# A change to a kernel

A Trainium2 kernel in raw Bass. Each change is traced through the code before it is run; then its result is given, and at the end why.

## The inputs

From the reference program:

~~~python
kernel_name = 'mk_early_fusion_d1_tok_img1024_r4_4831ce'
~~~

The reference program's inputs, by name, type and shape:

~~~text
x: float32 [16, 3, 96, 96]
txt: float32 [16, 32, 256]
L0_tok_cls_token: float32 [1, 1, 256]
L0_tok_cls_pos_embedding: float32 [1, 1, 256]
L0_tok_ln1_g: float32 [768]
L0_tok_ln1_b: float32 [768]
L0_tok_W: float32 [768, 256]
L0_tok_bias: float32 [256]
L0_tok_ln2_g: float32 [256]
L0_tok_ln2_b: float32 [256]
L0_attn_wq: float32 [256, 256]
L0_attn_wk: float32 [256, 256]
L0_attn_wv: float32 [256, 256]
L0_ffn_shared_up: float32 [1, 256, 1024]
L0_ffn_shared_down: float32 [1, 1024, 256]
L0_ffn_routed_up: float32 [8, 256, 1024]
L0_ffn_routed_down: float32 [8, 1024, 256]
L0_ffn_router_w: float32 [256, 8]
~~~

## The kernel

This version passes the check below. Parts that the changes do not touch are left out, as marked.

~~~python
from contextlib import ExitStack
import concourse.bass as bass
from concourse import mybir
F32 = mybir.dt.float32
F32R = mybir.dt.float32r
I32 = mybir.dt.int32
U32 = mybir.dt.uint32
ALU = mybir.AluOpType
ACT = mybir.ActivationFunctionType
AX = mybir.AxisListType
P = 128
NB, NPATCH, NTXT, D, F, NE = 16, 36, 32, 256, 1024, 8
SEQ = 1 + NPATCH + NTXT
T = NB * SEQ
PATCH = 768
EPS = 1e-5
KD = D // P
KF = F // P
TOK = 96
NTOK = NB * NPATCH // TOK
KP = PATCH // P
GB = 4
NG = NB // GB
GT = GB * SEQ
QSCALE = 1.0 / 16.0
NT = -(-T // P)
TPAD = NT * P
ROWS = [min(P, T - P * i) for i in range(NT)]
NBUF_FLAT = 3
LAG = 3
SG = 3
NSG = NT // SG
SN = SG * P
TILES = (2 * T - 1) // P + NE
XW = D + 5
C_TOK, C_EXP, C_GATE = D, D + 1, D + 3
CAP = -(-T // P)
RING = 3
EW = 2 * KD * F
UPW = KD * F
NX = NE + 1
S_VALID, S_RANK, S_THR, S_TILE = 0, NT, NT + NE, NT + NE + CAP
S_TOK = S_TILE + TILES
S_ONE = S_TOK + NT + 1
NSMALL = S_ONE + NE
def fusion_layer(nc, patches, txt, cls_token, cls_pos, ln1_gb, tok_w, tok_bias, ln2_g, ln2_b,
# ... lines 47 to 50 left out
    def sb(name, shape, dt=F32, where=ctx, side="left"):
        return where.enter_context(nc.sbuf_tensor(name, shape, dt, side=side))
    def sem(name):
        return ctx.enter_context(nc.semaphore(name))
    img_d = nc.dram_tensor("img_tokens", [NB * NPATCH, D], F32).ap()
    h2_d = nc.dram_tensor("h_after_attention", [T, D], F32).ap()
    slots_d = nc.dram_tensor("slots", [TILES * P, XW], F32).ap()
    with ctx:
# ... lines 59 to 71 left out
        rsm = sb("rsm", [P, 8, NT])
        rtab = sb("rtab", [P, 4, NE])
        rpick = sb("rpick", [P, 2, NT * NE])
        rsel = sb("rsel", [P, (NT + 1) * NE])
# ... lines 76 to 79 left out
        ekeep = sb("ekeep", [1, 2, TILES])
        ytab = sb("ytab", [1, 2, TILES])
        additions = sb("additions", [1, TILES], I32)
        tend_int = sb("tend_int", [1, NE], I32)
# ... lines 84 to 91 left out
        ring0 = early.enter_context(nc.sbuf_tensor("ring0", [P, 2 * EW], F32))
# ... lines 93 to 128 left out
        ring = sb("ring", [P, RING, 2, EW], F32R)
# ... lines 130 to 137 left out
        ps = ctx.enter_context(nc.psum_tensor("ps", [P, 8, 512], F32))
# ... lines 139 to 174 left out
        ffn_done, y_ready, y_out = sem("ffn_done"), sem("y_ready"), sem("y_out")
# ... lines 176 to 178 left out
        def flat_tiles_after(g):
            return [i for i in range(NT) if needs[i] == g]
# ... lines 181 to 184 left out
        def run_steps(eng, step):
            for s in range(-1, 3):
                step(s, s % 2, first=True, x=s >= 0, tr=s >= 0)
            pairs = (TILES - 2 - 3) // 2
            with eng.Fori(0, pairs) as i:
                for c in range(2):
                    step(2 * i + (3 + c), (3 + c) % 2)
            for s in range(3 + 2 * pairs, TILES + 1):
                step(s, s % 2, x=s + 2 < TILES, up=s + 1 < TILES, tr=s < TILES)
        @block.sync
        def _(sp):
            def load_patches(i0, i1):
                for i in range(i0, i1):
                    sp.dma_start(xp[:, i, :], patches[TOK * i:TOK * (i + 1), :]).then_inc(patches_in[i], 16)
# ... lines 199 to 210 left out
                sp.dma_start(wqk[:, n, :, :], w.rearrange("(k p) d -> p k d", p=P)).then_inc(attn_w_in, 16)
            sp.dma_start(wvs[:, :, :], wv.rearrange("(k p) d -> p k d", p=P)).then_inc(attn_w_in, 16)
            sp.dma_start(rope[:, :, :], c_rope).then_inc(rope_in, 16)
            sp.dma_start(small[:, :], c_small).then_inc(consts_in, 16)
            sp.dma_start(rw[:, :, :], router_w.rearrange("(k p) e -> p k e", p=P)).then_inc(router_in, 16)
            sp.wait_ge(cls_ready, 1)
            sp.dma_start(h[0:1, :, :], clsr[0:1, 2:3, :].to_broadcast([1, NB, D])).then_inc(text_in, 16)
            g = 0
            for i in range(NTOK):
                sp.wait_ge(t_done, i + 1)
                sp.dma_start(img_d[TOK * i:TOK * (i + 1), :], tt[:, i % 3, :]).then_inc(img_out[i], 16)
                while g < NG and NPATCH * GB * (g + 1) <= TOK * (i + 1):
                    for j in range(i + 1):
                        sp.wait_ge(img_out[j], 16)
                    sp.dma_start(h[1:1 + NPATCH, GB * g:GB * (g + 1), :],
                                 img_d[NPATCH * GB * g:NPATCH * GB * (g + 1), :].rearrange("(b s) d -> s b d", s=NPATCH)
                                 ).then_inc(h_in[g], 16)
                    g += 1
            sp.wait_ge(empty_row, 1)
            sp.dma_start(slots_d.rearrange("(t p) w -> p t w", p=P),
                         gact[:, 0:1, 0:XW].to_broadcast([P, TILES, XW])).then_inc(slots_init, 16)
            sp.dma_start(out[T:T + P, :], gact[:, 0, 0:D]).then_inc(slots_init, 16)
            for g in range(NG):
                sp.wait_ge(a_h2, g + 1)
                sp.dma_start(h2_d[GT * g:GT * (g + 1), :].rearrange("(b s) d -> s b d", s=SEQ),
                             h[:, GB * g:GB * (g + 1), :]).then_inc(h2_out[g], 16)
                sp.wait_ge(h2_out[g], 16)
                for i in flat_tiles_after(g + 1):
                    if i >= NBUF_FLAT:
                        sp.wait_ge(f_base, i - NBUF_FLAT + 1)
                        sp.wait_ge(f_normed, i - NBUF_FLAT + 1)
                    n = i % NBUF_FLAT
                    sp.dma_start(h2f[0:ROWS[i], n, :], h2_d[P * i:P * i + ROWS[i], :]).then_inc(f_in[n], 16)
            for q in range(NSG - 1):
                sp.wait_ge(s_base, SG * (q + 1))
                sp.dma_start(out[SN * q:SN * (q + 1), :].rearrange("(i p) d -> p i d", p=P),
                             base[:, SG * q:SG * (q + 1), :]).then_inc(base_out, 16)
            sp.wait_ge(slots_out, 16 * 2 * NT)
            for t in range(2):
                sp.dma_start(xg[:, t, :], slots_d[P * t:P * (t + 1), :]).then_inc(x_in[t], 16)
            with sp.Fori(0, (TILES - 3) // 2) as i:
                for c in range(2):
                    sp.wait_ge(x_tr, 2 * i + (1 + c))
                    sp.wait_ge(x_meta, 2 * i + (1 + c))
                    sp.dma_start(xg[:, c, :], slots_d[bass.ds(2 * P * i + P * (2 + c), P), :]).then_inc(x_in[c], 16)
            t = TILES - 1
            sp.wait_ge(x_tr, t - 1)
            sp.wait_ge(x_meta, t - 1)
            sp.dma_start(xg[:, t % 2, :], slots_d[P * t:P * (t + 1), :]).then_inc(x_in[t % 2], 16)
            sp.wait_ge(y_out, 16 * TILES)
        @block.gpsimd
        def _(pool):
            link_count = [0]
            def link(ins):
                link_count[0] += 1
                ins.then_inc(s_pool, 1)
                pool.wait_ge(s_pool, link_count[0])
            def load_weights(n):
                if n < 2 * NX:
                    if n >= 2:
                        pool.wait_ge(w_free, n - 1)
                    pool.dma_start(stage[:, n % 2, :], (w_up, w_dn)[n % 2][n // 2, :, :]).then_inc(w_in[n % 2], 16)
            def tiles_before(x):
                return pool.value_load(tend_int[0:1, x - 1:x], min_val=0, max_val=TILES)
            def split(x, part, c0, c1):
                pool.wait_ge(w_in[part], 16 * (x + 1))
                hi, lo = (ring[:, x % RING, v, UPW * part + c0:UPW * part + c1] for v in range(2))
                link(nc.gpsimd.tensor_scalar(hi, stage[:, part, c0:c1], 1.0, 0.0, ALU.mult, ALU.add))
                return nc.gpsimd.tensor_tensor(lo, stage[:, part, c0:c1], hi.bitcast(F32), ALU.subtract)
            def turn_done(x):
                pool.wait_ge(w_free, 2 * x + 2)
                pool.sem_inc(w_ready, 4)
            def prepare_half(x, part):
                if x > RING and part == 0:
                    pool.wait_ge(ffn_done, tiles_before(x - RING) + 1)
                    pool.sem_inc(slot_free, 1)
                elif x == RING and part == 0:
                    pool.wait_ge(ffn_done, 1)
                split(x, part, 0, UPW).then_inc(w_free, 1)
                if part == 1:
                    turn_done(x)
                load_weights(2 * x + part + 2)
            link(nc.gpsimd.memset(half_neg[:, :], -0.5))
            pool.sem_inc(half_ready, 1)
            nc.gpsimd.memset(hT_n[:, :, :, T:TPAD].bitcast(F32), 0.0).then_inc(pads, 1)
            def root(o, i, n, done):
                nc.gpsimd.tensor_tensor(o, i, half_neg[0:n, 0:o.shape[-1]], ALU.pow).then_inc(done, 1)
            def attention_root(g):
                pool.wait_ge(a_stats, g + 1)
                root(ars[:, g, :], amv[:, g, :, 1], SEQ, a_rstd)
            for k in range(NTOK + 4):
                if k < NTOK:
                    pool.wait_ge(t_stats, k + 1)
                    root(trs[:, k:k + 1], tmv[:, k, 1:2], TOK, t_rstd)
                if k == 3:
                    pool.wait_ge(tok_vec_in, 48)
                    pool.wait_ge(pe_in, 16)
                    link(nc.gpsimd.tensor_tensor(pe[:, :, :], pe[:, :, :],
                                                 vecs[:, 2:3, :].to_broadcast([TOK, NTOK, D]), ALU.add))
                    pool.wait_ge(cls_in, 32)
                    nc.gpsimd.tensor_tensor(clsr[:, 2, :], clsr[:, 0, :], clsr[:, 1, :], ALU.add).then_inc(cls_ready, 1)
                if k == NTOK + 3:
                    attention_root(1)
                i = k - 4
                if 0 <= i < NTOK:
                    pool.wait_ge(t_norm2, i + 1)
                    o = tt[:, i % 3, :]
                    link(nc.gpsimd.tensor_tensor(o, o, vecs[:, 1, :], ALU.mult))
                    nc.gpsimd.tensor_tensor(o, o, pe[:, i, :], ALU.add).then_inc(t_done, 1)
                if k == NTOK + 1:
                    attention_root(0)
                i = k - 3
                if 0 <= i < NTOK:
                    pool.wait_ge(t_stats2, i + 1)
                    root(trs[:, NTOK + i:NTOK + i + 1], tmv[:, NTOK + i, 1:2], TOK, t_rstd2)
                if k in (6, 7):
                    load_weights(k - 6)
            def attention_sin(g):
                if g == 0:
                    pool.wait_ge(rope_in, 16)
                if g >= 1:
                    pool.wait_ge(a_rope, g)
                for n in (1, 0) if g >= 1 else (1,):
                    pool.wait_ge(a_qks, 2 * g + 2 - n)
                    nc.gpsimd.tensor_tensor(
                        qsin[:, n, :, :].rearrange("p w (b s) -> p (w b) s", b=GB),
                        qks[:, n, :, :].rearrange("p w (b s) -> p (w b) s", b=GB),
                        rope[:, 1:2, :].to_broadcast([P, 2 * GB, SEQ]), ALU.mult).then_inc(a_sin, 1 if g >= 1 else 2)
            def flat_roots(g):
                for i in flat_tiles_after(g):
                    pool.wait_ge(f_stats, i + 1)
                    root(rs2[0:ROWS[i], i:i + 1], mv2[0:ROWS[i], i, 1:2], ROWS[i], f_rstd)
            def flat_bases(g):
                for i in flat_tiles_after(g):
                    pool.wait_ge(f_normed, i + 1)
                    r = ROWS[i]
                    nc.gpsimd.tensor_tensor(base[0:r, i, :], h2f[0:r, i % NBUF_FLAT, :], hx[0:r, i, 0:D],
                                            ALU.add).then_inc(f_base, 1)
            def shared_piece(n):
                part = n // 2
                last = split(0, part, UPW // 2 * (n % 2), UPW // 2 * (n % 2 + 1))
                if n % 2:
                    last.then_inc(w_free, 1)
                    if n == 3:
                        turn_done(0)
                    load_weights(part + 2)
            attention_root(2)
            attention_sin(0)
            pool.wait_ge(a_w, 1)
            pool.wait_ge(t_mm, NTOK)
            shared_piece(0)
            attention_root(3)
            for g in range(NG):
                if g + 1 < NG:
                    attention_sin(g + 1)
                if g < NG - 2:
                    shared_piece(g + 1)
                flat_roots(g)
                if g == NG - 2:
                    shared_piece(g + 1)
                flat_bases(g)
            pool.wait_ge(a_h2, NG)
            for g in range(NG):
                pool.wait_ge(h2_out[g], 16)
            split(1, 0, 0, UPW // 2)
            flat_roots(NG)
            split(1, 0, UPW // 2, UPW).then_inc(w_free, 1)
            load_weights(4)
            flat_bases(NG)
            prepare_half(1, 1)
            pool.wait_ge(slots_init, 32)
            pool.wait_ge(r_slots, 1)
            for i in range(NT):
                for k in range(2):
                    pool.indirect_dma_start(
                        slots_d, bass.IndirectOffsetOnAxis(ap=slot_i[0:ROWS[i], k, i:i + 1].bitcast(U32), axis=0),
                        hx[0:ROWS[i], i, :], None).then_inc(slots_out, 16)
            for x in range(2, NX):
                for part in range(2):
                    prepare_half(x, part)
            pool.wait_ge(base_out, 16 * (NSG + 1))
            pool.wait_ge(r_additions, 1)
            for t in range(TILES):
                if t >= 1:
                    pool.wait_ge(y_out, pool.value_load(additions[0:1, t:t + 1], min_val=16, max_val=16 * TILES))
                    pool.sem_inc(rows_free, 1)
                pool.wait_ge(y_ready, t + 1)
                pool.indirect_dma_start(out, bass.IndirectOffsetOnAxis(ap=dest[:, t:t + 1].bitcast(U32), axis=0),
                                        y_all[:, t, :], None, compute_op=ALU.add).then_inc(y_out, 16)
        @block.scalar
        def _(act):
            act.dma_start(mats[:, :, :], c_mats).then_inc(first_in, 16)
            act.dma_start(lngb[:, :, :], ln1_gb).then_inc(first_in, 16)
            act.wait_ge(half_ready, 1)
            nc.scalar.activation(warm[:, :], half_neg[:, 0:1], ACT.Identity)
            act.wait_ge(first_in, 32)
            for i in range(NTOK):
                act.wait_ge(t_tr, i + 1)
                if i >= 2:
                    act.wait_ge(t_mm, i - 1)
                for c in range(KP):
                    last = nc.scalar.activation(xT[:, i % 2, c, :],
                                                ps[:, 2 * (i % 2) + c // 3, TOK * (c % 3):TOK * (c % 3 + 1)],
                                                ACT.Identity, bias=lngb[:, 1, c:c + 1], scale=lngb[:, 0, c:c + 1])
                last.then_inc(t_aff, 1)
            def attention_norm(g):
                act.wait_ge(a_rstd, g + 1)
                act.wait_ge(a_norm_in, g + 1)
                if g >= 1:
                    act.wait_ge(a_tr, g)
                for b in range(GB):
                    last = nc.scalar.activation(hn[:, b, :], h[:, GB * g + b, :], ACT.Identity,
                                                bias=anb[:, g, b:b + 1], scale=ars[:, g, b:b + 1])
                last.then_inc(a_normed, 1)
            def attention_copy(g):
                act.wait_ge(a_tr, g + 1)
                if g >= 2:
                    act.wait_ge(a_v, g - 1)
                nc.scalar.activation(hT[:, g % 2, 0, :, :], ps[:, 0:2, 0:GT], ACT.Copy).then_inc(a_hT, 1)
            def attention_halves(g):
                act.wait_ge(a_qk, g + 1)
                if g >= 1:
                    act.wait_ge(a_sin, 2 * g)
                    act.wait_ge(a_rope, g)
                for n in (1, 0):
                    nc.scalar.activation(qks[:, n, :, :], ps[:, 2 + 2 * n:4 + 2 * n, 0:GT], ACT.Copy).then_inc(a_qks, 1)
            def attention_values(g):
                act.wait_ge(a_v, g + 1)
                if g >= 2:
                    act.wait_ge(a_pv, g - 1)
                nc.scalar.activation(vv[:, g % 2, :, :].rearrange("p (a b) d -> p a (b d)", a=2),
                                     ps[0:SEQ, 6:8, :], ACT.Copy).then_inc(a_vs, 1)
            def attention_exp(g):
                act.wait_ge(a_sub, g + 1)
                if g >= 1:
                    act.wait_ge(a_pT, g)
                nc.scalar.activation(pr[:, :, :], sc[:, :, :], ACT.Exp, scale=QSCALE).then_inc(a_exp, 1)
            def flat_high(tiles):
                for i in tiles:
                    act.wait_ge(f_tr, i + 1)
                    nc.scalar.activation(hT_n[:, 0, :, P * i:P * i + ROWS[i]],
                                         ps[:, flat_bank[i], 0:KD * P].rearrange("p (k t) -> p k t", k=KD)[:, :, 0:ROWS[i]],
                                         ACT.Copy).then_inc(f_hi, 1)
            attention_norm(0)
            attention_copy(0)
            attention_norm(1)
            attention_halves(0)
            attention_values(0)
            attention_copy(1)
            attention_norm(2)
            for g in range(NG):
                if g == NG - 1:
                    flat_high(flat_tiles_after(g - 1))
                attention_exp(g)
                if g + 1 < NG:
                    attention_halves(g + 1)
                if g + 2 < NG:
                    attention_copy(g + 2)
                if g + 1 < NG:
                    attention_values(g + 1)
                    flat_high(flat_tiles_after(g - 1))
                if g + 3 < NG:
                    attention_norm(g + 3)
            def shared_act(n0, n1):
                for n in range(n0, n1):
                    act.wait_ge(s_up, n + 1)
                    if n >= 2:
                        act.wait_ge(s_lo, n - 1)
                    nc.scalar.activation(gact[:, n % 2, :], ps[:, up_bank[n % 2], 0:SN], ACT.Gelu).then_inc(s_act, 1)
            act.wait_ge(slots_init, 32)
            def logits_copy(q):
                act.wait_ge(l_turned, q + 1)
                nc.scalar.activation(lturn[:, SN * q:SN * (q + 1)], ps[0:NE, 7, 0:SN], ACT.Copy).then_inc(l_taken, 1)
            shared_act(0, 5)
            flat_high(flat_tiles_after(NG - 1))
            logits_copy(0)
            shared_act(5, 6)
            flat_high(flat_tiles_after(NG)[:-1])
            logits_copy(1)
            flat_high(flat_tiles_after(NG)[-1:])
            shared_act(6, KF)
            logits_copy(2)
            act.wait_ge(r_sub, 1)
            nc.scalar.activation(rout[:, 1, :], rout[:, 0, :], ACT.Exp).then_inc(r_exp, 1)
            shared_act(KF, NSG * KF)
            def x_high(s, c, first=False):
                act.wait_ge(x_tr, s + 3)
                if not (first and s < 0):
                    act.wait_ge(e_up, 2 * s + 2)
                nc.scalar.activation(xgT[:, c, 0, :, :], ps[:, 4, 0:KD * P].rearrange("p (k t) -> p k t", k=KD),
                                     ACT.Copy).then_inc(x_hi, 1)
            for s in (-2, -1):
                x_high(s, s % 2, first=True)
            act.wait_ge(s_base, NT)
            i = SG * (NSG - 1)
            act.dma_start(out[P * i:P * (NT - 1), :].rearrange("(i p) d -> p i d", p=P),
                          base[:, i:NT - 1, :]).then_inc(base_out, 16)
            act.dma_start(out[P * (NT - 1):T, :], base[0:ROWS[-1], NT - 1, :]).then_inc(base_out, 16)
            def step(s, c, first=False, x=True, up=True, tr=True):
                if x:
                    x_high(s, c, first)
                if up:
                    if not (first and s < 1):
                        act.wait_ge(e_tr, 2 * s)
                    for half in range(2):
                        act.wait_ge(e_up, 2 * s + (3 + half))
                        nc.scalar.activation(hg[:, 1 - c, 512 * half:512 * (half + 1)], ps[:, hidden_bank + half, :],
                                             ACT.Gelu).then_inc(e_act, 1)
                if tr:
                    if not (first and s < 2):
                        act.wait_ge(ffn_done, s)
                    for half in range(2):
                        act.wait_ge(e_tr, 2 * s + (1 + half))
                        nc.scalar.activation(hgT[:, c, 0, 4 * half:4 * half + 4, :],
                                             ps[:, turned_bank + half, :].rearrange("p (k t) -> p k t", k=4),
                                             ACT.Copy).then_inc(e_hi, 1)
            run_steps(act, step)
        @block.tensor
        def _(te):
            def transpose(o, i, n):
                return nc.tensor.transpose(o, i, ident[0:n, 0:n])
            def ring_place(turn):
                return nc.s_assert_within(turn % 4, 0, RING - 1,
                                          skip_runtime_bounds_check_because="eplace is made of a place in the ring")
            te.wait_ge(first_in, 32)
            def tok_transposes(i):
                te.wait_ge(t_normed, i + 1)
                if i >= 2:
                    te.wait_ge(t_aff, i - 1)
                for c in range(KP):
                    last = transpose(ps[:, 2 * (i % 2) + c // 3, TOK * (c % 3):TOK * (c % 3 + 1)],
                                     xp[:, i, P * c:P * (c + 1)], TOK)
                last.then_inc(t_tr, 1)
            def tok_product(i):
                te.wait_ge(t_aff, i + 1)
                if i >= 2:
                    te.wait_ge(t_stats2, i - 1)
                for c in range(KP):
                    last = nc.tensor.matmul(ps[0:TOK, 4 + i % 2, 0:D], xT[:, i % 2, c, :], tw[:, c, :],
                                            start=c == 0, stop=c == KP - 1)
                last.then_inc(t_mm, 1)
            tok_transposes(0)
            te.wait_ge(tok_w_in, 16)
            for i in range(NTOK):
                if i + 1 < NTOK:
                    tok_transposes(i + 1)
                tok_product(i)
            def attention_transposes(g):
                te.wait_ge(a_normed, g + 1)
                if g >= 1:
                    te.wait_ge(a_low, g)
                if g >= 3:
                    te.wait_ge(a_h2, g - 2)
                for b in range(GB):
                    for c in range(KD):
                        last = transpose(ps[:, c, SEQ * b:SEQ * (b + 1)], hn[:, b, P * c:P * (c + 1)], SEQ)
                last.then_inc(a_tr, 1)
# ... lines 568 to 580 left out
            def attention_v(g):
                if g >= 1:
                    te.wait_ge(a_sub, g)
                    te.wait_ge(a_pTs, g)
                for b in (2, 3, 0, 1):
                    last = split_product(ps[0:SEQ, 6 + b // 2, D * (b % 2):D * (b % 2 + 1)],
                                         [([hT[:, g % 2, v, c, SEQ * b:SEQ * (b + 1)] for v in range(2)],
                                           [wv2[:, v, c, :] for v in range(2)]) for c in range(KD)])
                last.then_inc(a_v, 1)
            def attention_scores(g):
                te.wait_ge(a_rope, g + 1)
                te.wait_ge(a_vs, g + 1)
                for b in range(GB):
                    for c in range(KD):
                        last = nc.tensor.matmul(ps[0:SEQ, 7, SEQ * b:SEQ * (b + 1)], qk[:, c, 0, SEQ * b:SEQ * (b + 1)],
                                                qk[:, c, 1, SEQ * b:SEQ * (b + 1)], start=c == 0, stop=c == KD - 1)
                last.then_inc(a_scores, 1)
            def attention_probs(g):
                te.wait_ge(a_exp, g + 1)
                for b in range(GB):
                    last = transpose(ps[0:SEQ, 6, SEQ * b:SEQ * (b + 1)], pr[:, b, :], SEQ)
                last.then_inc(a_pT, 1)
            def attention_out(g):
                te.wait_ge(a_pTs, g + 1)
                te.wait_ge(a_low, min(g + 3, NG))
                for b in range(GB):
                    last = nc.tensor.matmul(ps[0:SEQ, b // 2, D * (b % 2):D * (b % 2 + 1)], prT[:, b, :],
                                            vv[:, g % 2, b, :], start=True, stop=True)
                last.then_inc(a_pv, 1)
# ... lines 610 to 622 left out
            def x_transposes(s, c, first=False):
                te.wait_ge(x_in[c], 8 * s + (32 - 8 * c))
                if not (first and s < -1):
                    te.wait_ge(x_lo, s + 2)
                for k in range(KD):
                    last = transpose(ps[:, 4, P * k:P * (k + 1)], xg[:, c, P * k:P * (k + 1)], P)
                last.then_inc(x_tr, 1)
            def x_transposes(s, c, first=False):
                te.wait_ge(x_in[c], 8 * s + (32 - 8 * c))
                if not (first and s < -1):
                    te.wait_ge(x_lo, s + 2)
                for k in range(KD):
                    last = transpose(ps[:, 4, P * k:P * (k + 1)], xg[:, c, P * k:P * (k + 1)], P)
                last.then_inc(x_tr, 1)
            def split_product(o, pairs):
                for n, (a, b) in enumerate(pairs):
                    nc.tensor.matmul(o, a[0], b[0], start=n == 0, stop=False)
                    nc.tensor.matmul(o, a[0], b[1], start=False, stop=False)
                    last = nc.tensor.matmul(o, a[1], b[0], start=False, stop=n == len(pairs) - 1)
                return last
            def router(q):
                te.wait_ge(a_sub, NG)
                te.wait_ge(rws_ready, 1)
                te.wait_ge(f_lo, SG * (q + 1))
                if q >= 1:
                    te.wait_ge(l_taken, q)
                split_product(ps[0:NE, 7, 0:SN],
                              [([rws[:, v, c, :] for v in range(2)],
                                [hT_n[:, v, c, SN * q:SN * (q + 1)] for v in range(2)])
                               for c in range(KD)]).then_inc(l_turned, 1)
            def router_turn():
                te.wait_ge(l_taken, NSG)
                for i in range(NT):
                    last = transpose(ps[:, 7, SN + NE * i:SN + NE * (i + 1)], lturn[:, P * i:P * (i + 1)], NE)
                last.then_inc(logits, 1)
            def shared_up(n0, n1):
                for n in range(n0, n1):
                    q, f = n // KF, n % KF
                    te.wait_ge(f_lo, SG * (q + 1))
                    if n >= 2:
                        te.wait_ge(s_act, n - 1)
                    split_product(ps[:, up_bank[n % 2], 0:SN],
                                  [([ring[:, 0, v, F * c + P * f:F * c + P * (f + 1)] for v in range(2)],
                                    [hT_n[:, v, c, SN * q:SN * (q + 1)] for v in range(2)]) for c in range(KD)]
                                  ).then_inc(s_up, 1)
# ... lines 668 to 682 left out
            def shared_steps(n0, n1):
                for n in range(n0, n1):
                    shared_up(n, n + 1)
                    shared_down(n - LAG, n - LAG + 1)
# ... lines 687 to 728 left out
            te.wait_ge(r_tiles, 1)
            first_turn = te.value_load(eplace[0:1, 0:1], min_val=4, max_val=4 * NX + RING)
            for n in range(NSG * KF - LAG, NSG * KF):
                shared_down(n, n + 1)
# ... lines 733 to 736 left out
            def step(s, c, first=False, x=True, up=True, tr=True):
                if x:
                    x_transposes(s, c, first)
                if up:
                    te.wait_ge(x_lo, s + 2)
                    if first and s == -1:
                        turn = first_turn
                    else:
                        turn = te.value_load(eplace[0:1, bass.ds(s + 1, 1)], min_val=4, max_val=4 * NX + RING)
                    te.wait_ge(w_ready, turn + 1)
                    place = ring_place(turn)
                    w = ring[:, bass.ds(place, 1), :, :].rearrange("p a v n -> p (a v) n")
                    for half in range(2):
                        if not (first and s < 0):
                            te.wait_ge(e_act, 2 * s + (1 + half))
                        split_product(ps[:, hidden_bank + half, :],
                                      [([xgT[:, 1 - c, v, k, :] for v in range(2)],
                                        [w[:, v, F * k + 512 * half:F * k + 512 * (half + 1)] for v in range(2)])
                                       for k in range(KD)]).then_inc(e_up, 1)
                if tr:
                    if first and s == 0:
                        te.wait_ge(s_base, NT)
                    for half in range(2):
                        te.wait_ge(e_act, 2 * s + (1 + half))
                        if not (first and s < 1):
                            te.wait_ge(e_lo, 2 * s + (half - 1))
                        for k in range(4):
                            f = 4 * half + k
                            last = transpose(ps[:, turned_bank + half, P * k:P * (k + 1)], hg[:, c, P * f:P * (f + 1)], P)
                        last.then_inc(e_tr, 1)
                if not (first and s < 1):
                    te.wait_ge(e_lo, 2 * s)
                    if not (first and s < 2):
                        te.wait_ge(y_ready, s - 1)
                    turn = te.value_load(eplace[0:1, bass.ds(s - 1, 1)], min_val=4, max_val=4 * NX + RING)
                    place = ring_place(turn)
                    w = ring[:, bass.ds(place, 1), :, :].rearrange("p a v n -> p (a v) n")
                    split_product(ps[:, 5, 0:D],
                                  [([hgT[:, 1 - c, v, k, :] for v in range(2)],
                                    [w[:, v, UPW + D * k:UPW + D * (k + 1)] for v in range(2)])
                                   for k in range(KF)]).then_inc(ffn_done, 1)
            run_steps(te, step)
        @block.vector
        def _(dve):
            v = nc.vector
            link_count = [0]
            def link(ins):
                link_count[0] += 1
                ins.then_inc(s_dve, 1)
                dve.wait_ge(s_dve, link_count[0])
            def tok_stats(i):
                dve.wait_ge(patches_in[i], 16)
                for j in range(2):
                    last = v.bn_stats(tst[:, i, 6 * j:6 * j + 6], xp[:, i, 384 * j:384 * (j + 1)])
                link(last)
                link(v.bn_aggr(tmv[:, i, :], tst[:, i, :]))
                v.tensor_scalar(tmv[:, i, 1:2], tmv[:, i, 1:2], EPS, None, ALU.add).then_inc(t_stats, 1)
            def tok_norm(i):
                dve.wait_ge(t_rstd, i + 1)
                v.tensor_scalar(xp[:, i, :], xp[:, i, :], tmv[:, i, 0:1], trs[:, i:i + 1], ALU.subtract,
                                ALU.mult).then_inc(t_normed, 1)
            def tok_stats2(i):
                dve.wait_ge(t_mm, i + 1)
                if i == 0:
                    dve.wait_ge(tok_vec_in, 48)
                if i >= 3:
                    dve.wait_ge(img_out[i - 3], 16)
                n = NTOK + i
                link(v.tensor_tensor(tt[:, i % 3, :], ps[0:TOK, 4 + i % 2, 0:D], vecs[:, 0, :], ALU.add))
                link(v.bn_stats(tst[:, n, 0:6], tt[:, i % 3, :]))
                link(v.bn_aggr(tmv[:, n, :], tst[:, n, 0:6]))
                v.tensor_scalar(tmv[:, n, 1:2], tmv[:, n, 1:2], EPS, None, ALU.add).then_inc(t_stats2, 1)
            def tok_norm2(i):
                dve.wait_ge(t_rstd2, i + 1)
                v.tensor_scalar(tt[:, i % 3, :], tt[:, i % 3, :], tmv[:, NTOK + i, 0:1], trs[:, NTOK + i:NTOK + i + 1],
                                ALU.subtract, ALU.mult).then_inc(t_norm2, 1)
            cos, sin = (rope[:, n:n + 1, :].to_broadcast([P, 2 * GB, SEQ]) for n in range(2))
            def attention_front(g):
                dve.wait_ge(h_in[g], 16)
                if g == 0:
                    dve.wait_ge(text_in, 32)
                for b in range(GB):
                    last = v.bn_stats(ast[:, g, b, :], h[:, GB * g + b, :])
                link(last)
                for b in range(GB):
                    last = v.bn_aggr(amv[:, g, b, :], ast[:, g, b, :])
                link(last)
                v.tensor_scalar(amv[:, g, :, 1], amv[:, g, :, 1], EPS, None, ALU.add).then_inc(a_stats, 1)
            def attention_bias(g):
                dve.wait_ge(a_rstd, g + 1)
                v.scalar_tensor_tensor(out=anb[:, g, :], in0=amv[:, g, :, 0], scalar=-1.0, in1=ars[:, g, :],
                                       op0=ALU.mult, op1=ALU.mult).then_inc(a_norm_in, 1)
            def attention_low(g):
                dve.wait_ge(a_hT, g + 1)
                v.tensor_tensor(hT[:, g % 2, 1, :, :], ps[:, 0:2, 0:GT], hT[:, g % 2, 0, :, :].bitcast(F32),
                                ALU.subtract).then_inc(a_low, 1)
            def attention_weights():
                dve.wait_ge(attn_w_in, 48)
                v.tensor_copy(wqk2[:, 0, :, :, :], wqk[:, :, :, :])
                link(v.tensor_copy(wv2[:, 0, :, :], wvs[:, :, :]))
                v.tensor_tensor(wqk2[:, 1, :, :, :], wqk[:, :, :, :], wqk2[:, 0, :, :, :].bitcast(F32), ALU.subtract)
                v.tensor_tensor(wv2[:, 1, :, :], wvs[:, :, :], wv2[:, 0, :, :].bitcast(F32),
                                ALU.subtract).then_inc(a_w, 1)
            def attention_rope(g):
# ... lines 841 to 845 left out
                for n in (1, 0):
                    dve.wait_ge(a_qks, 2 * g + 2 - n)
                    last = v.tensor_tensor(wide(qk[:, n, :, :]), wide(qks[:, n, :, :]), cos, ALU.mult)
                if g == 0:
                    last = v.tensor_tensor(wide(qsin[:, 0, :, :]), wide(qks[:, 0, :, :]), sin, ALU.mult)
                link(last)
                if 1 <= g < NG - 1:
# ... lines 853 to 860 left out
            def attention_softmax(g):
                dve.wait_ge(a_scores, g + 1)
                s3 = ps[0:SEQ, 7, 0:GT].rearrange("p (b s) -> p b s", b=GB)
                link(v.tensor_reduce(asm[:, 0, :], s3, AX.X, ALU.max))
                if g >= 1:
                    dve.wait_ge(a_exp, g)
                v.tensor_tensor(sc[:, :, :], s3, asm[:, 0, :].unsqueeze(2).to_broadcast([SEQ, GB, SEQ]),
                                ALU.subtract).then_inc(a_sub, 1)
            def attention_sums(g):
                dve.wait_ge(a_exp, g + 1)
                link(v.tensor_reduce(asm[:, 1, :], pr[:, :, :], AX.X, ALU.add))
                link(v.reciprocal(asm[:, 2, :], asm[:, 1, :]))
            def attention_probs(g):
                dve.wait_ge(a_pT, g + 1)
                if g >= 1:
                    dve.wait_ge(a_pv, g)
                v.tensor_copy(prT[:, :, :], ps[0:SEQ, 6, 0:GT].rearrange("p (b s) -> p b s", b=GB)).then_inc(a_pTs, 1)
            def attention_end(g):
                dve.wait_ge(a_pv, g + 1)
                for b in range(GB):
                    last = v.scalar_tensor_tensor(
                        out=h[:, GB * g + b, :], in0=ps[0:SEQ, b // 2, D * (b % 2):D * (b % 2 + 1)],
                        scalar=asm[:, 2, b:b + 1], in1=h[:, GB * g + b, :], op0=ALU.mult, op1=ALU.add)
                last.then_inc(a_h2, 1)
            def flat_stats(i):
                r = ROWS[i]
                dve.wait_ge(f_in[i % NBUF_FLAT], 16 * (i // NBUF_FLAT + 1))
                link(v.bn_stats(st2[0:r, i, :], h2f[0:r, i % NBUF_FLAT, :]))
                link(v.bn_aggr(mv2[0:r, i, :], st2[0:r, i, :]))
                v.tensor_scalar(mv2[0:r, i, 1:2], mv2[0:r, i, 1:2], EPS, None, ALU.add).then_inc(f_stats, 1)
            def flat_norm(i):
                r = ROWS[i]
                dve.wait_ge(f_rstd, i + 1)
                v.tensor_scalar(hx[0:r, i, 0:D], h2f[0:r, i % NBUF_FLAT, :], mv2[0:r, i, 0:1], rs2[0:r, i:i + 1], ALU.subtract,
                                ALU.mult).then_inc(f_normed, 1)
            def flat_low(tiles):
                for i in tiles:
                    r = ROWS[i]
                    dve.wait_ge(f_hi, i + 1)
                    cols = slice(P * i, P * i + r)
                    v.tensor_tensor(hT_n[:, 1, :, cols],
                                    ps[:, flat_bank[i], 0:KD * P].rearrange("p (k t) -> p k t", k=KD)[:, :, 0:r],
                                    hT_n[:, 0, :, cols].bitcast(F32), ALU.subtract).then_inc(f_lo, 1)
            for k in range(NTOK + 4):
                if k < NTOK:
                    tok_stats(k)
                if 0 <= k - 1 < NTOK:
                    tok_norm(k - 1)
                if k == NTOK + 3:
                    attention_low(0)
                if 0 <= k - 4 < NTOK:
                    tok_norm2(k - 4)
                if k == NTOK + 1:
                    attention_front(0)
                if 0 <= k - 3 < NTOK:
                    tok_stats2(k - 3)
                if k == NTOK + 1:
                    attention_bias(0)
                    attention_weights()
            attention_front(1)
            attention_bias(1)
            dve.wait_ge(consts_in, 16)
            link(v.memset(gact[:, 0, 0:XW], 0.0))
            v.memset(gact[:, 0, C_EXP:C_EXP + 2], -1.0)
            v.tensor_copy(gact[:, 0, C_TOK:C_TOK + 1], small[:, S_TOK + NT:S_TOK + NT + 1]).then_inc(empty_row, 1)
            v.tensor_copy(hx[:, :, C_TOK], small[:, S_TOK:S_TOK + NT])
            dve.wait_ge(router_in, 16)
            link(v.tensor_copy(rws[:, 0, :, :], rw[:, :, :]))
            v.tensor_tensor(rws[:, 1, :, :], rw[:, :, :], rws[:, 0, :, :].bitcast(F32), ALU.subtract).then_inc(rws_ready, 1)
            def shared_parts(n0, n1):
                for n in range(n0, n1):
                    q, f = n // KF, n % KF
                    dve.wait_ge(s_act, n + 1)
                    if q >= 1:
                        dve.wait_ge(s_down, n - KF + 1)
                    link(v.tensor_copy(hid[:, 0, f, :], gact[:, n % 2, :]))
                    v.tensor_tensor(hid[:, 1, f, :], gact[:, n % 2, :], hid[:, 0, f, :].bitcast(F32),
                                    ALU.subtract).then_inc(s_lo, 1)
            def shared_end(i0, i1):
                for i in range(i0, i1):
                    dve.wait_ge(s_down, KF * (i // SG + 1))
                    dve.wait_ge(f_base, i + 1)
                    r = ROWS[i]
                    v.tensor_tensor(base[0:r, i, :], base[0:r, i, :], ps[0:r, down_bank[i % SG], 0:D], ALU.add).then_inc(s_base, 1)
            attention_front(2)
            attention_rope(0)
            attention_low(1)
            attention_bias(2)
            for g in range(NG - 1):
                attention_softmax(g)
                for i in flat_tiles_after(g - 1):
                    flat_norm(i)
                if g == 0:
                    attention_front(3)
                attention_sums(g)
                attention_probs(g)
                attention_rope(g + 1)
                if g == 0:
                    attention_bias(3)
                for i in flat_tiles_after(g):
                    if g < NG - 2:
                        flat_stats(i)
                    else:
                        flat_norm(i)
                flat_low(flat_tiles_after(g - 1))
                if g < NG - 2:
                    attention_end(g)
            g = NG - 1
            attention_softmax(g)
            flat_low(flat_tiles_after(g - 1))
            attention_end(g - 1)
            attention_sums(g)
            attention_probs(g)
            dve.wait_ge(slots_init, 32)
            shared_parts(0, 1)
            attention_end(g)
            shared_parts(1, 2)
            for i in flat_tiles_after(g):
                flat_stats(i)
            for i in flat_tiles_after(NG - 1):
                flat_norm(i)
            shared_parts(2, 3)
            flat_low(flat_tiles_after(NG - 1))
            shared_parts(3, 4)
            for i in flat_tiles_after(NG):
                flat_stats(i)
            for i in flat_tiles_after(NG):
                flat_norm(i)
            shared_parts(4, 5)
            flat_low(flat_tiles_after(NG))
            shared_parts(5, KF)
            n3 = lambda a: a.rearrange("p (n e) -> p n e", e=NE)
            over_e = lambda a: a.unsqueeze(2).to_broadcast([P, NT, NE])
            rank = small[:, S_RANK:S_RANK + NE].unsqueeze(1).to_broadcast([P, NT, NE])
            dve.wait_ge(logits, 1)
            lg = n3(ps[:, 7, SN:SN + NT * NE])
            link(v.tensor_reduce(rsm[:, 0, :], lg, AX.X, ALU.max))
            v.tensor_tensor(n3(rout[:, 0, :]), lg, over_e(rsm[:, 0, :]), ALU.subtract).then_inc(r_sub, 1)
            dve.wait_ge(r_exp, 1)
            link(v.tensor_reduce(rsm[:, 1, :], n3(rout[:, 1, :]), AX.X, ALU.add))
            link(v.reciprocal(rsm[:, 2, :], rsm[:, 1, :]))
            link(v.tensor_tensor(n3(rout[:, 2, :]), n3(rout[:, 1, :]), over_e(rsm[:, 2, :]), ALU.mult))
            for k in range(2):
                pk, gk = rout[:, 2 + k, :], rsm[:, 3 + k, :]
                pick = rpick[:, k, :]
                link(v.tensor_reduce(gk, n3(pk), AX.X, ALU.max))
                link(v.tensor_tensor(n3(rout[:, 4, :]), n3(pk), over_e(gk), ALU.is_equal))
                link(v.tensor_tensor(n3(rout[:, 4, :]), n3(rout[:, 4, :]), rank, ALU.mult))
                link(v.tensor_reduce(rsm[:, 5 + k, :], n3(rout[:, 4, :]), AX.X, ALU.max))
                link(v.tensor_tensor(n3(pick), over_e(rsm[:, 5 + k, :]), rank, ALU.is_equal))
                if k == 0:
                    link(v.scalar_tensor_tensor(out=rout[:, 3, :], in0=pick, scalar=-2.0, in1=pk,
                                                op0=ALU.mult, op1=ALU.add))
            link(v.tensor_tensor(rsel[:, 0:NE * NT], rpick[:, 0, :], rpick[:, 1, :], ALU.add))
            v.memset(rsel[:, NE * NT:], 0.0)
            link(v.tensor_tensor(n3(rsel[:, 0:NE * NT]), n3(rsel[:, 0:NE * NT]),
                                 over_e(small[:, S_VALID:S_VALID + NT]), ALU.mult))
            for k in range(2):
                v.tensor_copy(hx[:, :, C_GATE + k], rsm[:, 3 + k, :])
                last = v.tensor_scalar(hx[:, :, C_EXP + k], rsm[:, 5 + k, :], -1.0, float(NE), ALU.mult, ALU.add)
            last.then_inc(r_mask, 1)
            shared_parts(KF, KF + 1)
            shared_end(0, SG)
            shared_parts(KF + 1, KF + 2)
            dve.wait_ge(r_prefix, 1)
            link(v.tensor_copy(rtab[:, 0, :], ps[:, 6, NE * NT:NE * (NT + 1)]))
            c3 = rcmp[:, :].rearrange("p (e k) -> p e k", k=CAP)
            link(v.tensor_tensor(c3, rtab[:, 0, :].unsqueeze(2).to_broadcast([P, NE, CAP]),
                                 small[:, S_THR:S_THR + CAP].unsqueeze(1).to_broadcast([P, NE, CAP]), ALU.is_gt))
            link(v.tensor_reduce(rtab[:, 1, :], c3, AX.X, ALU.add))
            link(v.tensor_tensor_scan(rtab[:, 2, :], small[:, S_ONE:S_ONE + NE], rtab[:, 1, :], 0.0, ALU.mult, ALU.add))
            link(v.tensor_tensor(rtab[:, 3, :], rtab[:, 2, :], rtab[:, 1, :], ALU.subtract))
            link(v.tensor_scalar(rtab[:, 3, :], rtab[:, 3, :], float(P), None, ALU.mult))
            link(v.tensor_tensor(n3(rout[:, 5, :]), n3(ps[:, 6, 0:NE * NT]),
                                 rtab[:, 3, :].unsqueeze(1).to_broadcast([P, NT, NE]), ALU.add))
            for k in range(2):
                link(v.tensor_tensor(rout[:, 6 + k, :], rout[:, 5, :], rpick[:, k, :], ALU.mult))
                link(v.tensor_reduce(rsm[:, k, :], n3(rout[:, 6 + k, :]), AX.X, ALU.add))
                link(v.tensor_copy(slot_i[:, k, :], rsm[:, k, :]))
            v.tensor_copy(tend_int[:, :], rtab[0:1, 2, :]).then_inc(r_slots, 1)
            shared_parts(KF + 2, KF + 4)
            e3 = ecmp[:, :].rearrange("p (t e) -> p t e", e=NE)
            link(v.tensor_tensor(e3, small[:, S_TILE:S_TILE + TILES].unsqueeze(2).to_broadcast([P, TILES, NE]),
                                 rtab[:, 2, :].unsqueeze(1).to_broadcast([P, TILES, NE]), ALU.is_ge))
            link(v.tensor_reduce(etab[:, :], e3, AX.X, ALU.add))
            link(v.tensor_scalar(etab[:, :], etab[:, :], float(NE - 1), None, ALU.min))
            link(v.tensor_scalar(ekeep[:, 0, :], etab[0:1, :], float(RING - 1), float(-RING), ALU.is_ge, ALU.mult))
            link(v.tensor_scalar(ekeep[:, 1, :], etab[0:1, :], float(2 * RING - 1), float(-RING), ALU.is_ge, ALU.mult))
            link(v.tensor_tensor(ekeep[:, 0, :], ekeep[:, 0, :], ekeep[:, 1, :], ALU.add))
            link(v.tensor_scalar(ekeep[:, 1, :], etab[0:1, :], 5.0, 5.0, ALU.mult, ALU.add))
            v.tensor_tensor(eplace[:, :], ekeep[:, 0, :], ekeep[:, 1, :], ALU.add).then_inc(r_tiles, 1)
            shared_parts(KF + 4, 2 * KF + 2)
            shared_end(SG, 2 * SG)
            def x_low(s, c, first=False):
                dve.wait_ge(x_in[c], 8 * s + (32 - 8 * c))
                et = etab[:, bass.ds(s + 2, 1)]
                if not (first and s < 0):
                    dve.wait_ge(x_meta, s + 1)
                v.scalar_tensor_tensor(out=junk[:, c, :], in0=xg[:, c, C_EXP:C_EXP + 2], scalar=et,
                                       in1=xg[:, c, C_GATE:C_GATE + 2], op0=ALU.is_equal, op1=ALU.mult,
                                       accum_out=gate[:, bass.ds(s + 2, 1)])
                v.tensor_copy(dest[:, bass.ds(s + 2, 1)], xg[:, c, C_TOK:C_TOK + 1]).then_inc(x_meta, 1)
                dve.wait_ge(x_hi, s + 3)
                v.tensor_tensor(xgT[:, c, 1, :, :], ps[:, 4, 0:KD * P].rearrange("p (k t) -> p k t", k=KD),
                                xgT[:, c, 0, :, :].bitcast(F32), ALU.subtract).then_inc(x_lo, 1)
            shared_parts(2 * KF + 2, 3 * KF)
            for s in (-2, -1):
                x_low(s, s % 2, first=True)
            shared_end(2 * SG, NT)
            tile_no = small[0:1, S_TILE:S_TILE + TILES]
            link(v.tensor_tensor(e3[0:1], e3[0:1], rtab[0:1, 2, :].unsqueeze(1).to_broadcast([1, TILES, NE]), ALU.mult))
            link(v.tensor_reduce(ytab[:, 0, :], e3[0:1], AX.X, ALU.max))
            link(v.scalar_tensor_tensor(out=ytab[:, 1, :], in0=tile_no, scalar=rtab[0:1, 2, NE - 1:NE], in1=tile_no,
                                        op0=ALU.is_ge, op1=ALU.mult))
            link(v.tensor_tensor(ytab[:, 0, :], ytab[:, 0, :], ytab[:, 1, :], ALU.max))
            v.tensor_scalar(additions[:, :], ytab[:, 0, :], 1.0, 16.0, ALU.max, ALU.mult).then_inc(r_additions, 1)
            def step(s, c, first=False, x=True, up=True, tr=True):
                if x:
                    x_low(s, c, first)
                if tr:
                    for half in range(2):
                        dve.wait_ge(e_hi, 2 * s + (1 + half))
                        v.tensor_tensor(hgT[:, c, 1, 4 * half:4 * half + 4, :],
                                        ps[:, turned_bank + half, :].rearrange("p (k t) -> p k t", k=4),
                                        hgT[:, c, 0, 4 * half:4 * half + 4, :].bitcast(F32),
                                        ALU.subtract).then_inc(e_lo, 1)
                if not (first and s < 1):
                    dve.wait_ge(ffn_done, s + 1)
                    dve.wait_ge(x_meta, s)
                    v.tensor_scalar(y_all[:, bass.ds(s - 1, 1), :].rearrange("p a d -> p (a d)"), ps[:, 5, 0:D],
                                    gate[:, bass.ds(s - 1, 1)], None, ALU.mult).then_inc(y_ready, 1)
            run_steps(dve, step)
def kernel(**inputs):
    import numpy as np
    import concourse.bacc as bacc
    from concourse.bass_utils import run_bass_kernel_spmd
    a = {k.removeprefix("L0_"): np.asarray(v) for k, v in inputs.items()}
    f32 = np.float32
    side, ps = 6, 16
    patches = a["x"].reshape(NB, 3, side, ps, side, ps).transpose(0, 2, 4, 3, 5, 1).reshape(NB * NPATCH, PATCH)
    halves = np.concatenate([np.arange(0, D, 2), np.arange(1, D, 2)])
    up = np.concatenate([a["ffn_shared_up"], a["ffn_routed_up"]])
    down = np.concatenate([a["ffn_shared_down"], a["ffn_routed_down"]])
    k = np.arange(P)
    mats = np.stack([np.eye(P), k[:, None] < k[None, :], np.ones((P, P))], 1).astype(f32)
    tok = P * np.arange(NT + 1)[None, :] + k[:, None]
    tok[:, NT] = T + k
    row = lambda x: np.broadcast_to(np.asarray(x)[None, :], (P, len(x)))
    small = np.concatenate([tok[:, :NT] < T, row(NE - np.arange(NE)), row(np.r_[-1, P * np.arange(1, CAP)]), row(np.arange(TILES)),
                            tok, row(np.ones(NE))], 1).astype(f32)
    omega = (1.0 / f32(10000.0) ** (np.arange(D // 4, dtype=f32) / f32(D // 4 - 1))).astype(f32)
    yy, xx = np.meshgrid(np.arange(side), np.arange(side), indexing="ij")
    ya, xa = (v.reshape(-1)[:, None].astype(f32) * omega[None, :] for v in (yy, xx))
    pe = np.concatenate([np.sin(xa), np.cos(xa), np.sin(ya), np.cos(ya)], 1).astype(f32)
    pe = pe[np.arange(NB * NPATCH) % NPATCH].reshape(NTOK, TOK, D).transpose(1, 0, 2)
    theta = np.power(f32(10000.0), (f32(-2.0) * (np.arange(D // 2, dtype=f32) - f32(1.0)) / f32(D)).astype(f32)).astype(f32)
    angle = theta[:, None] * np.arange(SEQ, dtype=f32)[None, :]
    rope = np.stack([np.cos(angle), np.sin(angle)], 1).astype(f32)
    arrays = {
        "patches": patches, "txt": a["txt"], "cls_token": a["tok_cls_token"].reshape(1, D),
        "cls_pos": a["tok_cls_pos_embedding"].reshape(1, D), "ln1_gb": np.stack([a["tok_ln1_g"], a["tok_ln1_b"]]).reshape(2, KP, P).transpose(2, 0, 1),
        "tok_w": a["tok_W"], "tok_bias": a["tok_bias"], "ln2_g": a["tok_ln2_g"], "ln2_b": a["tok_ln2_b"],
        "wq": a["attn_wq"][halves].T, "wk": a["attn_wk"][halves].T, "wv": a["attn_wv"].T,
        "w_up": up.reshape(NX, KD, P, F).transpose(0, 2, 1, 3).reshape(NX, P, UPW),
        "w_dn": down.reshape(NX, KF, P, D).transpose(0, 2, 1, 3).reshape(NX, P, UPW),
        "router_w": a["ffn_router_w"], "c_mats": mats, "c_small": small, "c_pe": pe, "c_rope": rope,
    }
    nc = bacc.Bacc("TRN2", target_bir_lowering=False, num_devices=1)
    data, args = {}, {}
    for name, v in arrays.items():
        data[f"in_{name}"] = np.ascontiguousarray(v)
        args[name] = nc.dram_tensor(f"in_{name}", v.shape, F32, kind="ExternalInput").ap()
    args["out"] = nc.dram_tensor("out_tokens", (T + P, D), F32, kind="ExternalOutput").ap()
    fusion_layer(nc, **args)
    r = run_bass_kernel_spmd(nc, [data], core_ids=[0])
    return r.results[0]["out_tokens"][:T].reshape(NB, SEQ, D)
~~~

## The check

Each version is built for the chip and then run in the instruction-level simulator with its race detector on. The run must end, and the outputs must be finite and agree with the reference within bounds. A version can fail by a data race, a semaphore race, a deadlock, NaN or inf, wrong values, a read of memory that it has not written, or a refusal by the build. The simulator fills memory that was never written with NaN and refuses most reads of bytes that still belong to an earlier tile.

## Change 1, to the kernel above

~~~diff
--- before.py
+++ after.py
@@ -1070,9 +1070,6 @@
             tile_no = small[0:1, S_TILE:S_TILE + TILES]
             link(v.tensor_tensor(e3[0:1], e3[0:1], rtab[0:1, 2, :].unsqueeze(1).to_broadcast([1, TILES, NE]), ALU.mult))
             link(v.tensor_reduce(ytab[:, 0, :], e3[0:1], AX.X, ALU.max))
-            link(v.scalar_tensor_tensor(out=ytab[:, 1, :], in0=tile_no, scalar=rtab[0:1, 2, NE - 1:NE], in1=tile_no,
-                                        op0=ALU.is_ge, op1=ALU.mult))
-            link(v.tensor_tensor(ytab[:, 0, :], ytab[:, 0, :], ytab[:, 1, :], ALU.max))
             v.tensor_scalar(additions[:, :], ytab[:, 0, :], 1.0, 16.0, ALU.max, ALU.mult).then_inc(r_additions, 1)
             def step(s, c, first=False, x=True, up=True, tr=True):
                 if x:
~~~

### Trace

1. The diff has one hunk, in the vector block after `shared_end(2 * SG, NT)`.
   - It removes the linked `scalar_tensor_tensor` that wrote `ytab[:, 1, :]` from `tile_no` and `rtab[0:1, 2, NE - 1:NE]`.
   - It removes the linked `tensor_tensor` max of `ytab[:, 0, :]` with `ytab[:, 1, :]`.
   - What remains is `additions = max(ytab[0], 1) * 16`, int32 `[1, TILES]`. The semaphores touched are `s_dve` (two fewer links) and, downstream, `y_out`.

2. Do the removed links break the `s_dve` count? `link` increments the Python counter and waits on that same value, so two fewer calls lower both sides together. The kept line `link(v.tensor_reduce(ytab[:, 0, :], e3[0:1], AX.X, ALU.max))` writes row 0 and is waited for before `additions` reads it. Row 1 of `ytab` now has no reader in the printed lines. No unwritten read arises, and no operand is new.

3. Meaning of `ytab[:, 0, :]`. `e3[t, e]` is `tile t >= rtab[2, e]`, where `rtab[2]` is the running end tile per expert. It is multiplied by that end, and the maximum is the largest end not above t, which is the first tile of t's expert. The pool side is:
   `pool.wait_ge(y_out, pool.value_load(additions[0:1, t:t + 1], ...))`, then `wait_ge(y_ready, t + 1)`, then the accumulating `indirect_dma_start(out, ...)` with `.then_inc(y_out, 16)`.

4. Sizes. T = 16*69 = 1104, so 2208 slots are chosen and TILES = 2207//128 + 8 = 25. The tiles in use number sum max(1, ceil(n_e/128)), between 18 and 25. With about 64 padding rows per expert, the total is (2208 + 512)/128, about 21. Take E = 21 as the last end: tiles 21 to 24 hold no token.

5. First trips, assuming expert 0 has tiles 0 to 2. t = 0 does not wait. t = 1 waits for 16 through the max with 1. t = 2 waits for 16, so tiles 1 and 2 may be in flight together. Do they share rows? A token chooses an expert at most once, so their real rows differ. Padding rows appear only in the last tile of an expert, so the dump rows `out[T:T + P]` are named by one tile of the group. The next expert's first tile, t = 3, waits for 48, which is every earlier addition in full. That closes the middle trips; the removed term was zero for every t below E.

6. Last trips, t >= E. Which rows do they name? `slots_d` is filled from `gact[:, 0:1, 0:XW]`, whose `C_TOK` column is copied from `small[:, S_TOK + NT:S_TOK + NT + 1]`, and the host sets `tok[:, NT] = T + k`. The scatter never overwrites these slots. So `dest[p, t] = T + p` for each trailing tile, and all of them add into the same 128 rows of `out`.

7. Waits for trailing tiles. Before the change, `tile_no >= E` times `tile_no` gave t, so tile 22 waited for 352 and tile 23 for 368: a full chain. After it, the maximum end is 21 for all of them, so tiles 21, 22, 23 and 24 each wait for 336. Tile 21's wait establishes that; the next ones pass at once.

8. Does something else order tile 22's addition after tile 21's? `y_ready` is incremented by the vector `tensor_scalar` into `y_all`, which waits for `ffn_done` and `x_meta`, not for `y_out`. Each tile has its own slice of `y_all`. Both DMAs come from the pool queue, but the Trainium skill's page "DMA: Bandwidth & Descriptors" says that two DMAs through one engine or queue are not ordered, and that an accumulating DMA beside another access of the same bytes needs the earlier one's semaphore. `sp.wait_ge(y_out, 16 * TILES)` comes only at the end. The pair stays open.

9. Would values show it? The trailing slots carry expert -1, so `is_equal` yields gate 0 and the added rows are zeros. The host returns `[:T]` only. Numbers therefore stay right, and a deadlock is excluded because every wait only became smaller. The compute spacing between tiles may separate the DMAs in time, but that is no ordering.

10. Weighing. The race needs two trailing tiles, so E at most 23, meaning padding of at most 736 rows; typical routing gives about 512. The expected failure is two unordered accumulating writes to `out[T:T + P]` by consecutive trailing tiles. The remaining doubt is whether the detector resolves indirect rows of DRAM and how the routing falls. The forecast is a data race.

Verdict before the run: it fails with a data race (chance of passing: 14 in 100).

### Result

The version failed with a data race.

~~~text
RaceCondition: Single-core race (core 0)
READ(out_tokens) without proper synchronization with prior op WRITE(out_tokens) that updates y_out to 352, but this READ only waited on y_out >= 336. Both are SDMA packets (numbered per (queue, engine) ring, over the whole run, in the order their producers registered them): prior is packet #57 on SWDGE queue 0 (qPoolDynamic) engine 0; current is packet #58 on SWDGE queue 0 (qPoolDynamic) engine 0: same ring (engine 0), but no packet from #57 up to (not including) #58 carries DMB, and a bit on the later packet itself orders nothing before it. Remedy: DMB on the earlier packet (or one between th [cut]
Prior Instruction I-893 :  PL DMACopy out=[dt.float32@out_tokens_set:[[256, 1232], [1, 256]]] in=[dt.float32@y_all_set+5376:[[6400, 128], [1, 256]], dt.uint32@dest_set+21:[[25, 128], [1, 1]], R[Pool_last_index_891]] queue=qPoolDynamic mode=Copy oob_is_err=True cce_op=AluOpType.add single_packet=False ant_dge_precooked=False  update:S[y_out]+=16
Current Instruction I-908 :  PL DMACopy out=[dt.float32@out_tokens_set:[[256, 1232], [1, 256]]] in=[dt.float32@y_all_set+5632:[[6400, 128], [1, 256]], dt.uint32@dest_set+22:[[25, 128], [1, 1]], R[Pool_last_index_906]] queue=qPoolDynamic mode=Copy oob_is_err=True cce_op=AluOpType.add single_packet=False ant_dge_precooked=False  update:S[y_out]+=16
~~~

## Trying a fix

Step 7 found this. `y_all_set+5376` is tile 21, whose addition takes `y_out` to 352; `y_all_set+5632` is tile 22, which waited only for 336. The repair must chain trailing tiles; the pool loop can do so with constants, leaving both vector instructions removed. The message is cut.

~~~diff
--- before.py
+++ after.py
@@ -393,5 +393,8 @@
             for t in range(TILES):
                 if t >= 1:
-                    pool.wait_ge(y_out, pool.value_load(additions[0:1, t:t + 1], min_val=16, max_val=16 * TILES))
+                    if t > TILES - NE + 1:
+                        pool.wait_ge(y_out, 16 * t)
+                    else:
+                        pool.wait_ge(y_out, pool.value_load(additions[0:1, t:t + 1], min_val=16, max_val=16 * TILES))
                     pool.sem_inc(rows_free, 1)
                 pool.wait_ge(y_ready, t + 1)
~~~

The 2208 choices fill at least 18 tiles, so the second trailing tile is at least 19, and `TILES - NE + 1` is 18. Tiles 19 to 24 now wait for every earlier addition; tile 18 already does if it is the first trailing one. All counted additions are issued earlier by the same loop, so no wait lacks its increments. `rows_free` counts are unchanged. The remaining risk is a left-out use of `rows_free` or a hidden fault. Chance of passing: 94 in 100.

The patched version passed the check.

The pass confirms that static waits close the race; the patched version was not run on a chip. The patch cures the fault and leaves both vector instructions removed. It adds more order than needed: a used tile above 18 now waits for every earlier addition, even where an earlier tile of its own expert names other rows, so that possible overlap is given up. No other printed place needs mending.

## Why change 1 failed

Additions into the same rows must be chained: the Trainium skill's page "DMA: Bandwidth & Descriptors" has an accumulating DMA wait for the earlier one's semaphore. Before the change, the removed `scalar_tensor_tensor` gave a trailing tile its own number, and the removed max made that number the wait.

On a chip the returned result would likely be unharmed (not run). The filled slots carry expert -1, so `is_equal` makes the gate 0; zeros are added, and the host returns only `[:T]`. A lost addition there changes nothing returned.

The trace in hindsight. The forecast of the verdict was right. Steps 6 to 8 decided it, and they hold. The end of 21 in step 4 was a guess from typical routing, and the message bears it out. The result settles both doubts of step 10. The detector does resolve the indirect rows: with an end of 21 and at most 9 tiles for one expert, some later expert has two tiles, which wait for the same count and would otherwise be reported in the kernel before the change too. The routing leaves at least two trailing tiles. The patched version's pass shows no second fault behind the first.

To carry over. When a term is removed from a table of wait values, evaluate the table for the trailing entries that hold no real work, and check whether their accumulating DMAs name the same destination rows.
